# A change to a kernel

A Trainium2 kernel in raw Bass. Each change is traced through the code before it is run; then its result is given, and at the end why.

## The inputs

From the reference program:

~~~python
kernel_name = 'mk_flamingo_gated_d1_seqx_r8_9b2ece'
~~~

The reference program's inputs, by name, type and shape:

~~~text
x: float32 [2, 512, 128]
ctx_1024: float32 [2, 77, 128]
g_xattn: float32 [1]
g_ffn: float32 [1]
L0_xattn_Wq: float32 [128, 128]
L0_xattn_bq: float32 [128]
L0_xattn_Wk: float32 [128, 128]
L0_xattn_bk: float32 [128]
L0_xattn_Wv: float32 [128, 128]
L0_xattn_bv: float32 [128]
L0_ffn_w12: float32 [8, 512, 128]
L0_ffn_w3: float32 [8, 128, 256]
L0_ffn_gate_w: float32 [8, 128]
~~~

## The kernel

This version passes the check below. Parts that the changes do not touch are left out, as marked.

~~~python
import concourse.bass as bass
from concourse import mybir
from contextlib import ExitStack
F32 = mybir.dt.float32
F32R = mybir.dt.float32r
U32 = mybir.dt.uint32
ALU = mybir.AluOpType
ACT = mybir.ActivationFunctionType
AX = mybir.AxisListType
P = 128
B = 2
T = 4
TOK = P * T
D = 128
J = 77
E = 8
HALVES = 2 * E
WCOL = 3 * P
EPS = 1e-5
SCALE = float(D) ** -0.5
# ... lines 21 to 27 stand in the diff
RING = 8
SHORT = 4
DOWN_LAG = 8
SPLIT = 4
LOW_BY_VECTOR = STEPS - 1
# ... lines 33 to 47 stand in the diff
    x_rows = x.rearrange("b (p i) d -> b p i d", i=T)
    out_rows = out.rearrange("b (p i) d -> b p i d", i=T)
    with ExitStack() as ctx:
        def sb(name, shape, dt=F32):
            return ctx.enter_context(nc.sbuf_tensor(name, shape, dt))
        def bank(name):
            return ctx.enter_context(nc.psum_tensor(name, [P, 512], F32))
        def sem(name):
            return ctx.enter_context(nc.semaphore(name))
        par_a = sb("par_a", [P, COLS_A])
        par_q = sb("par_q", [P, D])
        par_b = sb("par_b", [P, COLS_B])
        w_raw = sb("w_raw", [P, HALVES, WCOL])
# ... lines 61 to 67 stand in the diff
        table_load = sb("table_load", [P, T])
        number = sb("number", [P, T, 2, E])
        sel = sb("sel", [2 * E, E])
        pick = sb("pick", [P, E, P], F32R)
        gates = sb("gates", [P, 2])
        half_gate = sb("half_gate", [P, 2])
        gate_pair = sb("gate_pair", [P, 2, E], F32R)
        wq_sum = sb("wq_sum", [P, 1])
        wq_centred = sb("wq_centred", [P, D])
# ... lines 77 to 83 stand in the diff
        rstd = sb("rstd", [P, 2 * B, T])
        x_col = sb("x_col", [P, B, TOK])
        sim = sb("sim", [P, B, T, J])
# ... lines 87 to 93 stand in the diff
        x2 = sb("x2", [P, B, T, D])
        x2_n = sb("x2_n", [P, B, T, D])
# ... lines 96 to 109 stand in the diff
        spread_1 = sb("spread_1", [P, E, TOK])
        silu = sb("silu", [P, SHORT, TOK])
# ... lines 112 to 115 left out
        y_col = x_col
        y_rest = x_col[:, 0]
        y_out = x2_n
        H1 = [bank("H1a"), bank("H1b")]
        H2 = [bank("H2a"), bank("H2b")]
        PB = [bank("PBa"), bank("PBb")]
        Y = [bank("Ya"), bank("Yb")]
        H1.append(PB[0])
        H2.append(PB[1])
# ... lines 125 to 136 stand in the diff
            return tiles(banks[b][i], n)[:, i]
        s_x = [sem("x_landed0"), sem("x_landed1")]
        s_par_a, s_par_q, s_par_b = sem("params_a_landed"), sem("params_q_landed"), sem("params_b_landed")
        s_w = [sem(f"weights_landed{q}") for q in range(len(PIECES))]
        s_out = sem("out_written")
        s_scratch, s_spread = sem("probs_in_scratch"), [sem(f"probs_spread{q}") for q in range(E // 2)]
# ... lines 143 to 149 stand in the diff
        s_sim, s_top, s_exp = sem("sim_psum"), sem("top_ready"), sem("exp_ready")
        s_et, s_ec, s_o = sem("exp_transposed_psum"), sem("exp_columns_ready"), sem("attended_psum")
# ... lines 152 to 157 stand in the diff
        s_silu, s_glu, s_hid = sem("silu_ready"), sem("glu_ready"), sem("hidden_ready")
        s_hhi, s_hlo, s_hlo_v = sem("hidden_hi_ready"), sem("hidden_lo_ready"), sem("hidden_lo_ready_vector")
        s_y = sem("y_added")
        s_whi, s_wlo = sem("w_hi_ready"), sem("w_lo_ready")
        s_yc, s_yt, s_fin = sem("y_columns_ready"), sem("y_transposed_psum"), sem("result_ready")
        block = ctx.enter_context(nc.Block())
        @block.sync
        def _(sp):
            sp.dma_start(x_in[:, 0], x_rows[0]).then_inc(s_x[0], 16)
            sp.dma_start(par_q[:], params_q).then_inc(s_par_q, 16)
            sp.dma_start(par_b[:], params_b).then_inc(s_par_b, 16)
            sp.dma_start(x_in[:, 1], x_rows[1]).then_inc(s_x[1], 16)
# ... lines 170 to 177 left out
            for q in range(E // 2):
                sp.dma_start(spread_1[:, 2 * q:2 * q + 2],
                             scratch[2 * q:2 * q + 2].unsqueeze(0).broadcast_to([P, 2, TOK])).then_inc(s_spread[q], 16)
            sp.wait_ge(s_fin, 1)
            sp.dma_start(out_rows[0], y_out[:, 0]).then_inc(s_out, 16)
            for half, rows in enumerate(HALF_TILES):
                sp.wait_ge(s_fin, 2 + 2 * half)
                sp.dma_start(out_rows[1][:, rows], y_out[:, 1, rows]).then_inc(s_out, 16)
# ... lines 186 to 199 stand in the diff
                               op=ALU.add).then_inc(s_const, 1)
            pool.wait_ge(s_const, 7)
            pool.tensor_copy(pick[0:2 * E], sel[:].unsqueeze(2).broadcast_to([2 * E, E, P])).then_inc(s_const, 1)
            def power(k, batch, which_tiles):
                pool.wait_ge(s_var, k + 1)
                pool.tensor_tensor(out=rstd[:, batch, which_tiles], in0=var_eps[:, batch, which_tiles],
                                   in1=minus_half[:, which_tiles], op=ALU.pow).then_inc(s_rstd, 1)
            def w_low(h):
                pool.wait_ge(s_whi, h + 1)
                pool.tensor_tensor(out=w_lo[:, h], in0=w_raw[:, h], in1=w_hi[:, h], op=ALU.subtract).then_inc(s_wlo, 1)
            def low_part(s):
# ... lines 211 to 213 left out
                pool.tensor_tensor(out=hid_lo[:, s % RING], in0=hid[:, s % SHORT], in1=hid_hi[:, s % RING],
                                   op=ALU.subtract).then_inc(s_hlo, 1)
            gate_w = par_b[:, C_GATE:C_GATE + E]
            pool.wait_ge(s_par_b, 16)
            pool.tensor_copy(gate_pair[:, 0], gate_w).then_inc(s_gp, 1)
# ... lines 219 to 231 stand in the diff
                w_low(h)
            power(4, 3, slice(0, T))
# ... lines 234 to 239 left out
            for s in range(6, STEPS):
# ... lines 241 to 243 left out
        def _(act):
            act.dma_start(par_a[:], params_a).then_inc(s_par_a, 16)
            act.wait_ge(s_const, 2)
            act.activation(table_load[:], minus_half[:], ACT.Exp)
            def w_high(h):
                if h == 0 or PIECE_OF[h] != PIECE_OF[h - 1]:
                    act.wait_ge(s_w[PIECE_OF[h]], 16)
                act.activation(w_hi[:, h], w_raw[:, h], ACT.Copy).then_inc(s_whi, 1)
            def x_columns(b):
                act.wait_ge(s_xt, b + 1)
                act.activation(x_col[:, b], ps_x[b][:], ACT.Copy).then_inc(s_xc, 1)
            def exps(b, i, tops):
                act.wait_ge(s_top, tops)
                act.activation(e_row[:, b, i], sim[:, b, i], ACT.Exp, bias=top[:, b, i:i + 1],
                               accum_out=e_sum[:, b, i:i + 1]).then_inc(s_exp, 1)
            def exp_columns(b, k, first, n):
                cols = slice(first * P, (first + n) * P)
                act.wait_ge(s_et, k + 1)
                act.activation(e_col[:, b, cols], ps_e[b][first][0:J, cols], ACT.Copy).then_inc(s_ec, 1)
            def x2_high(b, k, cols):
                act.wait_ge(s_x2t, k + 1)
# ... lines 265 to 271 stand in the diff
                    act.activation(prob_col[:], ps_prob[b][:], ACT.Copy).then_inc(s_pc, 1)
                else:
                    act.activation(prob_row[:], ps_prob[b][0:E], ACT.Copy).then_inc(s_pc, 1)
            def bring(g):
                e = g - E
                act.wait_ge(s_spread[e // 2], 16)
                act.wait_ge(s_hid, 2 * g - 2)
                act.activation(PB[g % 2][:], spread_1[:, e], ACT.Copy).then_inc(s_pb1, 1)
            act.wait_ge(s_kps, 1)
            act.activation(k_col[:], ps_k[:, 0:B * J], ACT.Identity, bias=par_a[:, C_BK:C_BK + 1]).then_inc(s_k, 1)
            act.wait_ge(s_aps, 1)
            act.activation(a_col[:], ps_a[:, 0:B * J], ACT.Copy, scale=SCALE).then_inc(s_a, 1)
            x_columns(0)
            act.wait_ge(s_cps, 1)
# ... lines 286 to 301 stand in the diff
            exps(1, 0, T + 1)
            exps(1, 1, T + 1)
            w_high(5)
            x2_high(0, 1, HALF_COLS[1])
# ... lines 306 to 311 stand in the diff
                    act.wait_ge(s_glu, s - SHORT + 1)
                act.activation(silu[:, s % SHORT], H1[bank_of(s)][:], ACT.Silu).then_inc(s_silu, 1)
            def hidden_high(s):
# ... lines 315 to 317 left out
                act.activation(hid_hi[:, s % RING], hid[:, s % SHORT], ACT.Copy).then_inc(s_hhi, 1)
            for s in range(STEPS):
                silu_step(s)
                for g in range(E, HALVES):
# ... lines 322 to 334 stand in the diff
                    for i in range(2 * (s - 8), 2 * (s - 8) + 2):
                        act.activation(x2_n[:, 1, i], x2[:, 1, i], ACT.Identity, bias=shift_n[:, i:i + 1],
                                       scale=rstd[:, 3, i:i + 1]).then_inc(s_xn, 1)
                if s == 11:
                    x2_high(1, 2, slice(0, TOK))
                if s == 14:
                    gap(1)
                if s == 17:
                    prob_columns(1)
# ... lines 344 to 350 stand in the diff
            act.wait_ge(s_yt, 1)
            act.wait_ge(s_y, STEPS - SPLIT + 2)
            act.activation(y_rest[:, HALF_COLS[1]], ps_rest[:, HALF_COLS[1]], ACT.Copy).then_inc(s_yc, 1)
        @block.vector
        def _(dve):
            links = [0]
            def note(instruction):
                links[0] += 1
                instruction.then_inc(s_chain, 1)
            def all_noted():
                dve.wait_ge(s_chain, links[0])
            def chain(instruction):
                note(instruction)
                all_noted()
            dve.memset(zeros_r[:].bitcast(F32), 0.0).then_inc(s_zeros, 1)
            dve.memset(prob_pair[:].rearrange("p i m -> p (i m)").bitcast(F32), 0.0).then_inc(s_zeros, 1)
            def part_stats(k, i, rows):
                note(dve.bn_stats(stats[:, k, i], rows))
            def variances(k, which_tiles):
                all_noted()
                for i in range(which_tiles.start, which_tiles.stop):
                    note(dve.bn_aggr(moments[:, k, i], stats[:, k, i]))
                all_noted()
                dve.tensor_tensor(var_eps[:, k, which_tiles], moments[:, k, which_tiles, 1], eps[:, which_tiles],
                                  ALU.add).then_inc(s_var, 1)
            def sim_tile(b, i):
                note(dve.scalar_tensor_tensor(out=sim[:, b, i], in0=tile_of(ps_sim, b, i, J),
                                              scalar=rstd[:, b, i:i + 1], in1=c_all[:, b], op0=ALU.mult, op1=ALU.add))
            def top_tiles(b, which_tiles, link):
# ... lines 380 to 395 stand in the diff
                                             op1=ALU.mult).then_inc(s_xn, 1)
            def x2_low(b, k, cols):
                dve.wait_ge(s_xhi, k + 1)
# ... lines 399 to 434 stand in the diff
                if s >= RING:
                    dve.wait_ge(s_hid, s - RING + 1)
                dve.tensor_tensor(glu[:, s % RING], silu[:, s % SHORT], H2[bank_of(s)][:], ALU.mult).then_inc(s_glu, 1)
            def hidden_step(s):
                dve.wait_ge(s_glu, s + 1)
                if s < HALVES:
                    dve.wait_ge(s_pb, s // 2 + 1)
                else:
                    dve.wait_ge(s_pb1, s // 2 + 1 - E)
                if s >= SHORT:
                    dve.wait_ge(s_hlo, s - SHORT + 1)
                dve.tensor_tensor(hid[:, s % SHORT], glu[:, s % RING], PB[s // 2 % 2][:], ALU.mult).then_inc(s_hid, 1)
            all_tiles = slice(0, T)
            dve.wait_ge(s_par_q, 16)
            chain(dve.reduce_sum(wq_sum[:], par_q[:], AX.X))
            dve.scalar_tensor_tensor(out=wq_centred[:], in0=wq_sum[:].broadcast_to([P, D]), scalar=-1.0 / D, in1=par_q[:],
                                     op0=ALU.mult, op1=ALU.add).then_inc(s_wq, 1)
            dve.wait_ge(s_x[0], 16)
            for i in range(T):
                part_stats(0, i, x_in[:, 0, i])
            dve.wait_ge(s_const, 4)
            variances(0, all_tiles)
# ... lines 457 to 462 stand in the diff
            sim_tile(0, 0)
            dve.wait_ge(s_sim, 2)
            sim_tile(0, 1)
            top_tiles(0, slice(0, 1), links[0] - 1)
            dve.wait_ge(s_sim, 3)
            sim_tile(0, 2)
            top_tiles(0, slice(1, 2), links[0] - 1)
            dve.wait_ge(s_sim, 4)
# ... lines 471 to 483 stand in the diff
            dve.wait_ge(s_o, 2)
            residual_tile(0, 1)
            dve.wait_ge(s_chain, links[0] - 1)
            part_stats(B, 0, x2[:, 0, 0])
# ... lines 488 to 527 stand in the diff
                    residual_tile(1, 1)
                if s == 4:
                    residual_tile(1, 2)
                    residual_tile(1, 3)
                    all_noted()
                    part_stats(B + 1, 0, x2[:, 1, 0])
                    part_stats(B + 1, 1, x2[:, 1, 1])
                if s == 5:
# ... lines 536 to 542 stand in the diff
                    dve.scalar_tensor_tensor(out=shift_n[:], in0=moments[:, B + 1, :, 0], scalar=-1.0, in1=rstd[:, B + 1],
                                             op0=ALU.mult, op1=ALU.mult).then_inc(s_nmr, 1)
                if s == 11:
                    x2_low(1, 2, slice(0, TOK))
                if s == 13:
                    best_two(1)
                if s == 14:
                    places(1)
                if s == 15:
                    probabilities(1)
# ... lines 553 to 560 stand in the diff
            dve.tensor_tensor(hid_lo[:, s % RING], hid[:, s % SHORT], hid_hi[:, s % RING].bitcast(F32),
                              ALU.subtract).then_inc(s_hlo_v, 1)
            dve.wait_ge(s_yt, 2)
            for rows in HALF_TILES:
                dve.tensor_tensor(y_out[:, 1, rows], x2[:, 1, rows], tiles(ps_fin[1])[:, rows], ALU.add).then_inc(s_fin, 1)
            dve.wait_ge(s_yt, 3)
            dve.wait_ge(s_fin, 3)
            dve.tensor_tensor(y_out[:, 1, rows], y_out[:, 1, rows], tiles(ps_fin[2])[:, rows], ALU.add).then_inc(s_fin, 1)
        @block.tensor
        def _(pe):
            def keep_warm(passes, bank_):
                zeros = zeros_r[:].unsqueeze(1).broadcast_to([P, TOK // P, P])
                for _ in range(passes):
                    pe.matmul(tiles(bank_), zeros_r[:], zeros, start=True, stop=True)
# ... lines 575 to 606 stand in the diff
                bank_ = (H1, H2)[part][bank_of(s)]
                weights_ = (w_lo if low else w_hi)[:, h, part * P:(part + 1) * P]
                return pe.matmul(bank_[:, cols], weights_, x_part[:, b, cols], start=start, stop=stop,
                                 skip_group_check=True)
            def up(s):
# ... lines 612 to 616 left out
                if s >= 3:
                    pe.wait_ge(s_glu, s - 2 if s < 5 else s - 1)
                for part, ready in enumerate((s_h1, s_h2)):
                    up_part(s, part, False, x2_hi, start=True)
                    up_part(s, part, False, x2_lo)
                    up_part(s, part, True, x2_hi, stop=True).then_inc(ready, 1)
# ... lines 623 to 628 stand in the diff
            def down(s, cols=slice(0, TOK), rest=False):
                b, h = divmod(s, HALVES)
                bank_ = ps_rest if rest else Y[b]
                first = s == STEPS - SPLIT if rest else h == 0
                w3 = slice(2 * P, 3 * P)
# ... lines 634 to 637 left out
                pe.matmul(bank_[:, cols], w_hi[:, h, w3], hid_hi[:, s % RING, cols], start=first, stop=False,
                          skip_group_check=True)
                pe.matmul(bank_[:, cols], w_hi[:, h, w3], hid_lo[:, s % RING, cols], start=False, stop=False,
                          skip_group_check=True)
                return pe.matmul(bank_[:, cols], w_lo[:, h, w3], hid_hi[:, s % RING, cols], start=False, stop=True,
                                 skip_group_check=True)
# ... lines 644 to 650 stand in the diff
            ctx_col = par_a[:, C_CTX:C_CTX + B * J]
            pe.wait_ge(s_par_a, 16)
            pe.matmul(ps_k[:, 0:B * J], par_a[:, C_WK:C_WK + D], ctx_col, start=True, stop=True).then_inc(s_kps, 1)
            pe.wait_ge(s_const, 3)
            x_transposes(0)
            pe.wait_ge(s_k, 1)
            pe.wait_ge(s_wq, 1)
# ... lines 658 to 672 stand in the diff
                pe.wait_ge(s_exp, i + 1)
                return exp_transpose(0, i)
            exp_transpose_0(0).then_inc(s_et, 1)
            exp_transpose_0(1).then_inc(s_et, 1)
            pe.wait_ge(s_v, 1)
# ... lines 678 to 689 stand in the diff
            last.then_inc(s_sim, 1)
            x2_transpose(0, 0)
            x2_transpose(0, 1).then_inc(s_x2t, 1)
# ... lines 693 to 702 stand in the diff
            x2_transpose(0, 2)
            x2_transpose(0, 3).then_inc(s_x2t, 1)
            pe.wait_ge(s_xlo, 1)
# ... lines 706 to 713 stand in the diff
                up_part(0, part, True, x2_hi, second)
# ... lines 715 to 721 stand in the diff
                up_part(1, part, True, x2_hi, second, stop=True).then_inc(ready, 1)
            for s in range(STEPS):
                if s >= 2:
                    up(s)
                if s == 1:
                    pe.wait_ge(s_exp, 2 * T)
                    for i in range(T):
                        last = exp_transpose(1, i)
                    last.then_inc(s_et, 1)
                if s == 2:
                    pe.wait_ge(s_ec, 4)
# ... lines 733 to 739 stand in the diff
                    if spread_step(g) == s:
# ... lines 741 to 743 left out
                if s == 10:
                    for i in range(T):
                        last = x2_transpose(1, i)
# ... lines 747 to 753 stand in the diff
                    y_transposes(0, y_col[:, 0], slice(0, T))
            for s in range(STEPS - DOWN_LAG, STEPS - SPLIT):
                down(s).then_inc(s_y, 1)
            for s in range(STEPS - SPLIT, STEPS):
                last = down(s, HALF_COLS[0])
            last.then_inc(s_y, 1)
            pe.wait_ge(s_glu, STEPS)
            for s in range(STEPS - SPLIT, STEPS):
                last = down(s, HALF_COLS[1], rest=True)
                if s == STEPS - 2:
                    y_transposes(1, y_col[:, 1], slice(0, T))
            last.then_inc(s_y, 1)
            y_transposes(2, y_rest, HALF_TILES[1])
def kernel(x, ctx_1024, g_xattn, g_ffn, L0_xattn_Wq, L0_xattn_bq, L0_xattn_Wk, L0_xattn_bk, L0_xattn_Wv,
           L0_xattn_bv, L0_ffn_w12, L0_ffn_w3, L0_ffn_gate_w):
    import numpy as np
    import concourse.bacc as bacc
    from concourse.bass_utils import run_bass_kernel_spmd
    keys = [
        L0_xattn_Wk, np.reshape(np.transpose(ctx_1024, (2, 0, 1)), (D, B * J)),
        np.reshape(L0_xattn_bk, (D, 1)), np.reshape(L0_xattn_bq, (D, 1)),
    ]
# ... lines 776 to 782 stand in the diff
    w3 = np.transpose(np.reshape(L0_ffn_w3, (E, D, 2, P)), (3, 0, 2, 1))
    weights = np.concatenate([np.reshape(w12, (P, HALVES, 2 * P)), np.reshape(w3, (P, HALVES, P))], axis=2)
    arrays = {
        "x": np.ascontiguousarray(x),
        "params_a": np.ascontiguousarray(np.concatenate(keys, axis=1)),
        "params_q": np.ascontiguousarray(np.transpose(L0_xattn_Wq)),
        "params_b": np.ascontiguousarray(np.concatenate(others, axis=1)),
        "weights": np.ascontiguousarray(weights),
# ... lines 791 to 794 left out
    out = nc.dram_tensor("out", (B, TOK, D), F32, kind="ExternalOutput").ap()
# ... lines 796 to 799 left out
~~~

## The check

Each version is built for the chip and then run in the instruction-level simulator with its race detector on. The run must end, and the outputs must be finite and agree with the reference within bounds. A version can fail by a data race, a semaphore race, a deadlock, NaN or inf, wrong values, a read of memory that it has not written, or a refusal by the build. The simulator fills memory that was never written with NaN and refuses most reads of bytes that still belong to an earlier tile.

## Change 1, to the kernel above

~~~diff
--- before.py
+++ after.py
@@ -21,7 +21,8 @@
 C_WK, C_CTX, C_BK, C_BQ = 0, D, D + B * J, D + B * J + 1
 COLS_A = C_BQ + 1
 C_WV, C_GATE, C_GX, C_GF, C_BV = 0, D, D + E, D + E + 1, D + E + 2
-COLS_B = C_BV + D
+COLS_B = C_BV + 1
+DX = D + E
 PIECES = (2, 2, 4, 4, 4)
 PIECE_OF = [q for q, n in enumerate(PIECES) for _ in range(n)]
 STEPS = B * HALVES
@@ -33,15 +34,17 @@
 HALF_COLS = [slice(0, TOK // 2), slice(TOK // 2, TOK)]
 HALF_TILES = [slice(0, T // 2), slice(T // 2, T)]
 def hid_done(s):
-    if s < 5:
+    if s < 4:
         return 0
-    if s <= 18:
-        return s - 4
-    late = {19: 16, 20: 17, 21: 18, 22: 20, 23: 21}
-    return late.get(s, s - 2 if s < 27 else s - 1)
+    if s <= 16:
+        return s - 3
+    late = {17: 14, 18: 14, 19: 16, 20: 17, 21: 18, 22: 20, 23: 21, 24: 22, 25: 24, 26: 25, 27: 27}
+    return late.get(s, s)
+def high_done(s):
+    return hid_done(s - 1) if s < 29 else s
 def spread_step(g):
-    late = {0: 5, 1: 5, 8: 20, 9: 22, 10: 23, 11: 24, 12: 26, 13: 28, 14: 30, 15: 31}
-    return late.get(g, 2 * g + 4)
+    late = {0: 4, 1: 5, 8: 20, 9: 22, 10: 23, 11: 24, 12: 25, 13: 26, 14: 28, 15: 30}
+    return late.get(g, 2 * g + 3)
 def bank_of(s):
     return s if s < 3 else (s - 3) % 2
 def build(nc, x, params_a, params_q, params_b, weights, out, scratch):
@@ -61,7 +64,10 @@
         w_hi = sb("w_hi", [P, HALVES, WCOL], F32R)
         w_lo = sb("w_lo", [P, HALVES, WCOL], F32R)
         x_in = sb("x_in", [P, B, T, D])
-        ident = sb("ident", [P, P])
+        id_gate = sb("id_gate", [P, DX])
+        ident = id_gate[:, 0:D]
+        gate_c = id_gate[:, D:DX]
+        centre = sb("centre", [P, P])
         zeros_r = sb("zeros_r", [P, P], F32R)
         minus_half = sb("minus_half", [P, T])
         eps = sb("eps", [P, T])
@@ -77,7 +83,9 @@
         k_col = sb("k_col", [P, B * J])
         a_col = sb("a_col", [P, B * J])
         c_all = sb("c_all", [P, B, J])
-        v_row = sb("v_row", [J, B, D])
+        v_col = sb("v_col", [P, B * J])
+        v_row = sb("v_row", [J, B, DX])
+        xg = sb("xg", [P, T, E])
         stats = sb("stats", [P, 2 * B, T, 6])
         moments = sb("moments", [P, 2 * B, T, 2])
         var_eps = sb("var_eps", [P, 2 * B, T])
@@ -87,7 +95,6 @@
         top = sb("top", [P, B, T])
         e_row = sb("e_row", [P, B, T, J])
         e_sum = sb("e_sum", [P, B, T])
-        e_scale = sb("e_scale", [P, B, T])
         e_inv = sb("e_inv", [P, B, T])
         shift_n = sb("shift_n", [P, T])
         e_col = sb("e_col", [J, B, TOK])
@@ -96,14 +103,10 @@
         x2_hi = sb("x2_hi", [P, B, TOK], F32R)
         x2_lo = sb("x2_lo", [P, B, TOK], F32R)
         sc = sb("sc", [P, B, T, E])
-        best = sb("best", [P, B, T, E])
-        which = sb("which", [P, B, T, E], U32)
-        hot = sb("hot", [P, B, T, 2, E])
         diff = sb("diff", [P, B, T])
         half_tanh = sb("half_tanh", [P, B, T])
         p12 = sb("p12", [P, B, T, 2])
-        pr = sb("pr", [P, B, T, 2, E])
-        prob = sb("prob", [P, B, T, E])
+        prob_1 = sb("prob_1", [P, T, E])
         prob_pair = sb("prob_pair", [P, T, P], F32R)
         prob_col = sb("prob_col", [P, TOK], F32R)
         prob_row = sb("prob_row", [E, TOK])
@@ -125,12 +128,20 @@
         def tiles(b_, n=D):
             return b_[:, 0:T * n].rearrange("p (i n) -> p i n", n=n)
         ps_k, ps_a, ps_c, ps_v = H1[0], H1[1], H2[0], H2[1]
+        ps_vc, ps_g, ps_xg = H2[1], Y[1][:, 0:E], PB[1]
         ps_x = [PB[0], Y[1]]
         ps_sim = [[PB[1], Y[0], H1[0], H1[1]], [Y[1]] * T]
         ps_e = [[PB[0], H1[0], PB[0], PB[0]], [Y[1]] * T]
         ps_o = [[H1[1], H2[0], Y[0], H2[1]], [Y[1]] * T]
         ps_x2 = [[PB[1], PB[1], PB[0], PB[0]], [Y[1]] * T]
-        ps_gate, ps_prob = [Y[0], Y[1]], [Y[0], Y[1]]
+        ps_gate, ps_prob = Y[1], [Y[0], Y[1]]
+        room = [Y[b][:, 160:] for b in range(B)]
+        best = [r[:, 0:32].rearrange("p (i e) -> p i e", e=E) for r in room]
+        which = [r[:, 32:64].bitcast(U32).rearrange("p (i e) -> p i e", e=E) for r in room]
+        hot = [r[:, 64:128].rearrange("p (i r e) -> p i r e", r=2, e=E) for r in room]
+        pr = [r[:, 128:192].rearrange("p (i r e) -> p i r e", r=2, e=E) for r in room]
+        prob_0 = room[0][:, 192:224].rearrange("p (i e) -> p i e", e=E)
+        gap_0 = room[0][:, 224:228]
         ps_rest = H1[bank_of(STEPS - 2)]
         ps_fin = [Y[0], H2[bank_of(STEPS - 2)], H1[bank_of(STEPS - 1)]]
         def tile_of(banks, b, i, n=D):
@@ -143,7 +154,9 @@
         s_const, s_zeros, s_gates, s_gp = sem("pool_consts"), sem("zeros_ready"), sem("gates_ready"), sem("gate_pair_ready")
         s_kps, s_k, s_wq = sem("k_psum"), sem("k_ready"), sem("wq_centred_ready")
         s_aps, s_a, s_cps, s_c = sem("a_psum"), sem("a_ready"), sem("c_psum"), sem("c_ready")
-        s_vps, s_v = sem("v_psum"), sem("v_ready")
+        s_vcps, s_vc, s_vps, s_v = sem("v_columns_psum"), sem("v_columns_ready"), sem("v_psum"), sem("v_ready")
+        s_centre, s_gps, s_g = sem("centre_ready"), sem("gate_psum"), sem("gate_ready")
+        s_xgps, s_xg, s_sc0 = sem("x_gate_psum"), sem("x_gate_ready"), sem("scores_ready0")
         s_chain = sem("vector_chain")
         s_var, s_rstd = sem("variance_ready"), sem("rstd_ready")
         s_xt, s_xc = sem("x_transposed_psum"), sem("x_columns_ready")
@@ -152,6 +165,7 @@
         s_xn, s_nmr = sem("x2_normed_ready"), sem("minus_mean_rstd_ready")
         s_x2t, s_xhi, s_xlo = sem("x2_transposed_psum"), sem("x2_hi_ready"), sem("x2_lo_ready")
         s_sc, s_diff, s_gap = sem("gate_scores_psum"), sem("score_gap_ready"), sem("gap_tanh_ready")
+        s_p12 = sem("two_probs_ready")
         s_pp, s_pt, s_pc = sem("prob_pair_ready"), sem("probs_transposed_psum"), sem("prob_columns_ready")
         s_h1, s_h2, s_pb = sem("h1_psum"), sem("h2_psum"), sem("probs_spread_psum")
         s_pb1 = sem("probs_brought_psum")
@@ -186,14 +200,16 @@
             sp.wait_ge(s_out, 16 * 3)
         @block.gpsimd
         def _(pool):
-            pool.memset(ident[:], 0.0).then_inc(s_const, 1)
+            pool.memset(ident, 0.0).then_inc(s_const, 1)
             pool.memset(minus_half[:], -0.5).then_inc(s_const, 1)
             pool.wait_ge(s_const, 2)
-            pool.affine_select(out=ident[:], in_=ident[:], compare_op=ALU.not_equal, fill=1.0, base=0,
+            pool.affine_select(out=ident, in_=ident, compare_op=ALU.not_equal, fill=1.0, base=0,
                                pattern=[[-1, P]], channel_multiplier=1).then_inc(s_const, 1)
             pool.memset(eps[:], EPS).then_inc(s_const, 1)
             pool.iota(number[:], pattern=[[0, T], [0, 2], [1, E]], base=0, channel_multiplier=0,
                       allow_small_or_imprecise_dtypes=True).then_inc(s_const, 1)
+            pool.wait_ge(s_const, 3)
+            pool.tensor_scalar(centre[:], ident, -1.0 / D, None, ALU.add).then_inc(s_centre, 1)
             pool.memset(pick[:].rearrange("p e m -> p (e m)").bitcast(F32), 0.0).then_inc(s_const, 1)
             pool.wait_ge(s_const, 6)
             pool.tensor_tensor(out=sel[:], in0=ident[0:2 * E, 0:E], in1=ident[0:2 * E, E:2 * E],
@@ -219,13 +235,13 @@
             pool.wait_ge(s_gp, 1)
             pool.tensor_tensor(out=gate_pair[:, 1], in0=gate_w, in1=gate_pair[:, 0], op=ALU.subtract).then_inc(s_gp, 1)
             power(0, 0, slice(0, T))
+            power(1, 1, slice(0, T))
             w_low(0)
             w_low(1)
             pool.wait_ge(s_gates, 1)
             pool.tensor_scalar(half_gate[:, 0:1], gates[:, 1:2], 0.5, None, ALU.mult).then_inc(s_gp, 1)
             pool.tensor_scalar(half_gate[:, 1:2], gates[:, 1:2], -0.5, None, ALU.mult).then_inc(s_gp, 1)
-            power(1, 2, HALF_TILES[0])
-            power(2, 1, slice(0, T))
+            power(2, 2, HALF_TILES[0])
             power(3, 2, HALF_TILES[1])
             pool.wait_ge(s_xn, T)
             for h in range(2, 11):
@@ -265,7 +281,12 @@
                 act.activation(x2_hi[:, b, cols], ps_x2[b][2 * k % T][:, cols], ACT.Copy).then_inc(s_xhi, 1)
             def gap(b):
                 act.wait_ge(s_diff, b + 1)
-                act.activation(half_tanh[:, b], diff[:, b], ACT.Tanh, scale=0.5).then_inc(s_gap, 1)
+                act.activation(half_tanh[:, b], diff[:, b], ACT.Tanh, scale=-0.5).then_inc(s_gap, 1)
+                act.wait_ge(s_gp, 4)
+                act.wait_ge(s_gap, b + 1)
+                for r in range(2):
+                    act.activation(p12[:, b, :, r], half_tanh[:, b], ACT.Identity, bias=half_gate[:, 0:1],
+                                   scale=half_gate[:, 1 - r:2 - r]).then_inc(s_p12, 1)
             def prob_columns(b):
                 act.wait_ge(s_pt, b + 1)
                 if b == 0:
@@ -286,16 +307,20 @@
             act.activation(c_all[:].rearrange("p b j -> p (b j)"), ps_c[:, 0:B * J], ACT.Copy, scale=SCALE).then_inc(s_c, 1)
             act.wait_ge(s_par_b, 16)
             act.activation(gates[:], par_b[:, C_GX:C_GX + 2], ACT.Tanh).then_inc(s_gates, 1)
+            act.wait_ge(s_vcps, 1)
+            act.activation(v_col[:], ps_vc[:, 0:B * J], ACT.Identity, bias=par_b[:, C_BV:C_BV + 1]).then_inc(s_vc, 1)
             w_high(0)
-            w_high(1)
             exps(0, 0, 1)
             exps(0, 1, 2)
             exp_columns(0, 0, 0, 1)
             exp_columns(0, 1, 1, 1)
             exps(0, 2, 3)
             exps(0, 3, 4)
+            act.wait_ge(s_xgps, 1)
+            act.activation(xg[:].rearrange("p i e -> p (i e)"), ps_xg[:, 0:T * E], ACT.Copy).then_inc(s_xg, 1)
             exp_columns(0, 2, 2, 2)
             x_columns(1)
+            w_high(1)
             for h in range(2, 5):
                 w_high(h)
             x2_high(0, 0, HALF_COLS[0])
@@ -306,6 +331,7 @@
             exps(1, 2, T + 2)
             exps(1, 3, T + 2)
             act.activation(table_load[:], minus_half[:], ACT.Silu)
+            exp_columns(1, 3, 0, T)
             def silu_step(s):
                 act.wait_ge(s_h1, s + 1)
                 if s >= SHORT:
@@ -322,13 +348,12 @@
                     if spread_step(g) == s:
                         bring(g)
                 if s == 0:
-                    exp_columns(1, 3, 0, T)
                     gap(0)
                 if 6 + s < HALVES:
                     w_high(6 + s)
-                if s == 4:
+                if s == 3:
                     prob_columns(0)
-                for j in range(hid_done(s - 2) if s >= 2 else 0, hid_done(s - 1) if s >= 1 else 0):
+                for j in range(high_done(s - 1) if s else 0, high_done(s) if s else 0):
                     hidden_high(j)
                 if s in (8, 9):
                     act.wait_ge(s_nmr, 1)
@@ -344,7 +369,7 @@
                 if s == 24:
                     act.wait_ge(s_y, HALVES)
                     act.activation(y_col[:, 0], Y[0][:], ACT.Copy).then_inc(s_yc, 1)
-            for j in range(hid_done(STEPS - 2), STEPS):
+            for j in range(high_done(STEPS - 1), STEPS):
                 hidden_high(j)
             act.wait_ge(s_y, STEPS - SPLIT + 1)
             act.activation(y_col[:, 1], Y[1][:], ACT.Copy).then_inc(s_yc, 1)
@@ -380,16 +405,17 @@
                 dve.wait_ge(s_chain, link)
                 dve.tensor_reduce(top[:, b, which_tiles], sim[:, b, which_tiles], AX.X, ALU.max,
                                   negate=True).then_inc(s_top, 1)
-            def scales(b, which_tiles):
-                n = which_tiles.stop - which_tiles.start
-                chain(dve.reciprocal(e_inv[:, b, which_tiles], e_sum[:, b, which_tiles]))
-                note(dve.tensor_tensor(e_scale[:, b, which_tiles], e_inv[:, b, which_tiles],
-                                       gates[:, 0:1].broadcast_to([P, n]), ALU.mult))
+            def inverses(b, which_tiles):
+                note(dve.reciprocal(e_inv[:, b, which_tiles], e_sum[:, b, which_tiles]))
             def residual_tile(b, i):
-                note(dve.scalar_tensor_tensor(out=x2[:, b, i], in0=tile_of(ps_o, b, i), scalar=e_scale[:, b, i:i + 1],
-                                              in1=x_in[:, b, i], op0=ALU.mult, op1=ALU.add))
+                rows = ps_o[0][i][:, 0:D] if b == 0 else tile_of(ps_o, b, i)
+                note(dve.scalar_tensor_tensor(out=x2[:, b, i], in0=rows, scalar=e_inv[:, b, i:i + 1], in1=x_in[:, b, i],
+                                              op0=ALU.mult, op1=ALU.add))
+            def score_0(i):
+                dve.scalar_tensor_tensor(out=sc[:, 0, i], in0=ps_o[0][i][:, D:DX], scalar=e_inv[:, 0, i:i + 1], in1=xg[:, i],
+                                         op0=ALU.mult, op1=ALU.add).then_inc(s_sc0, 1)
             def normalise_half(half):
-                dve.wait_ge(s_rstd, 2 + 2 * half)
+                dve.wait_ge(s_rstd, 3 + half)
                 for i in range(2 * half, 2 * half + 2):
                     dve.scalar_tensor_tensor(out=x2_n[:, 0, i], in0=x2[:, 0, i], scalar=moments[:, B, i, 0:1],
                                              in1=rstd[:, B, i:i + 1].broadcast_to([P, D]), op0=ALU.subtract,
@@ -399,36 +425,41 @@
                 dve.tensor_tensor(x2_lo[:, b, cols], ps_x2[b][2 * k % T][:, cols], x2_hi[:, b, cols].bitcast(F32),
                                   ALU.subtract).then_inc(s_xlo, 1)
             def best_two(b):
-                dve.wait_ge(s_sc, b + 1)
-                pair = tiles(ps_gate[b], 2 * E).rearrange("p i (r e) -> p i e r", e=E)
-                chain(dve.tensor_reduce(sc[:, b], pair, AX.X, ALU.add))
+                if b == 1:
+                    dve.wait_ge(s_sc, 1)
+                    pair = tiles(ps_gate, 2 * E).rearrange("p i (r e) -> p i e r", e=E)
+                    note(dve.tensor_reduce(sc[:, 1], pair, AX.X, ALU.add))
+                    all_noted()
+                else:
+                    dve.wait_ge(s_sc0, T)
                 for i in range(T):
-                    note(dve.max(best[:, b, i], sc[:, b, i]))
+                    note(dve.max(best[b][:, i], sc[:, b, i]))
                 all_noted()
-                dve.tensor_tensor(diff[:, b], best[:, b, :, 1], best[:, b, :, 0], ALU.subtract).then_inc(s_diff, 1)
+                if b == 0:
+                    chain(dve.tensor_reduce(gap_0, best[0][:, :, 0:2], AX.X, ALU.subtract))
+                    dve.tensor_tensor(diff[:, 0], gap_0, rstd[:, B], ALU.mult).then_inc(s_diff, 1)
+                else:
+                    dve.tensor_reduce(diff[:, 1], best[1][:, :, 0:2], AX.X, ALU.subtract).then_inc(s_diff, 1)
             def places(b):
                 for i in range(T):
-                    note(dve.max_index(which[:, b, i], best[:, b, i], sc[:, b, i]))
+                    note(dve.max_index(which[b][:, i], best[b][:, i], sc[:, b, i]))
                 all_noted()
-                note(dve.tensor_tensor(hot[:, b], number[:], which[:, b, :, 0:2].unsqueeze(3).broadcast_to([P, T, 2, E]),
+                note(dve.tensor_tensor(hot[b], number[:], which[b][:, :, 0:2].unsqueeze(3).broadcast_to([P, T, 2, E]),
                                        ALU.is_equal))
             def probabilities(b):
-                dve.wait_ge(s_gap, b + 1)
-                dve.wait_ge(s_gp, 4)
-                for r in range(2):
-                    note(dve.scalar_tensor_tensor(out=p12[:, b, :, r], in0=half_tanh[:, b],
-                                                  scalar=half_gate[:, 1 - r:2 - r],
-                                                  in1=half_gate[:, 0:1].broadcast_to([P, T]), op0=ALU.mult, op1=ALU.add))
+                dve.wait_ge(s_p12, 2 * b + 2)
                 all_noted()
-                chain(dve.tensor_tensor(pr[:, b], hot[:, b], p12[:, b].unsqueeze(3).broadcast_to([P, T, 2, E]), ALU.mult))
+                chain(dve.tensor_tensor(pr[b], hot[b], p12[:, b].unsqueeze(3).broadcast_to([P, T, 2, E]), ALU.mult))
+                both = pr[b].rearrange("p i r e -> p i e r")
                 if b == 0:
-                    note(dve.tensor_tensor(prob_pair[:, :, 0:E], pr[:, b, :, 0], pr[:, b, :, 1], ALU.add))
-                    note(dve.tensor_tensor(prob[:, b], pr[:, b, :, 0], pr[:, b, :, 1], ALU.add))
+                    with nc.allow_low_precision(reason="the rounded part; the rest goes to the other half of the pair"):
+                        note(dve.tensor_reduce(prob_pair[:, :, 0:E], both, AX.X, ALU.add))
+                    note(dve.tensor_reduce(prob_0, both, AX.X, ALU.add))
                     all_noted()
-                    dve.tensor_tensor(prob_pair[:, :, E:2 * E], prob[:, b], prob_pair[:, :, 0:E].bitcast(F32),
+                    dve.tensor_tensor(prob_pair[:, :, E:2 * E], prob_0, prob_pair[:, :, 0:E].bitcast(F32),
                                       ALU.subtract).then_inc(s_pp, 1)
                 else:
-                    dve.tensor_tensor(prob[:, b], pr[:, b, :, 0], pr[:, b, :, 1], ALU.add).then_inc(s_pp, 1)
+                    dve.tensor_reduce(prob_1[:], both, AX.X, ALU.add).then_inc(s_pp, 1)
             def glu_step(s):
                 dve.wait_ge(s_silu, s + 1)
                 dve.wait_ge(s_h2, s + 1)
@@ -457,6 +488,9 @@
             dve.wait_ge(s_x[1], 16)
             for i in range(T):
                 part_stats(1, i, x_in[:, 1, i])
+            variances(1, all_tiles)
+            dve.wait_ge(s_gps, 1)
+            dve.tensor_copy(gate_c, ps_g).then_inc(s_g, 1)
             dve.wait_ge(s_c, 1)
             dve.wait_ge(s_rstd, 1)
             dve.wait_ge(s_sim, 1)
@@ -471,13 +505,12 @@
             sim_tile(0, 3)
             top_tiles(0, slice(2, 3), links[0] - 1)
             top_tiles(0, slice(3, 4), links[0])
-            dve.wait_ge(s_par_b, 16)
+            dve.wait_ge(s_gates, 1)
             dve.wait_ge(s_vps, 1)
-            dve.tensor_tensor(v_row[:], ps_v[0:J, 0:B * D].rearrange("p (b n) -> p b n", n=D),
-                              par_b[0:J, C_BV:C_BV + D].unsqueeze(1).broadcast_to([J, B, D]), ALU.add).then_inc(s_v, 1)
-            dve.wait_ge(s_gates, 1)
+            dve.tensor_scalar(v_row[:], ps_v[0:J, 0:B * DX].rearrange("p (b n) -> p b n", n=DX), gates[0:J, 0:1], None,
+                              ALU.mult).then_inc(s_v, 1)
             dve.wait_ge(s_exp, 2)
-            scales(0, HALF_TILES[0])
+            inverses(0, HALF_TILES[0])
             all_noted()
             dve.wait_ge(s_o, 1)
             residual_tile(0, 0)
@@ -488,40 +521,46 @@
             dve.wait_ge(s_chain, links[0] - 1)
             part_stats(B, 1, x2[:, 0, 1])
             variances(B, HALF_TILES[0])
-            variances(1, all_tiles)
             dve.wait_ge(s_exp, T)
-            scales(0, HALF_TILES[1])
+            inverses(0, HALF_TILES[1])
+            dve.wait_ge(s_o, 2)
+            dve.wait_ge(s_xg, 1)
+            score_0(0)
+            score_0(1)
             all_noted()
             dve.wait_ge(s_o, 3)
             residual_tile(0, 2)
             residual_tile(0, 3)
-            normalise_half(0)
             all_noted()
             part_stats(B, 2, x2[:, 0, 2])
+            normalise_half(0)
             part_stats(B, 3, x2[:, 0, 3])
             variances(B, HALF_TILES[1])
+            score_0(2)
+            score_0(3)
             x2_low(0, 0, HALF_COLS[0])
-            dve.wait_ge(s_rstd, 3)
+            normalise_half(1)
+            dve.wait_ge(s_rstd, 2)
             dve.wait_ge(s_sim, 5)
             sim_tile(1, 0)
             sim_tile(1, 1)
             top_tiles(1, HALF_TILES[0], links[0])
-            normalise_half(1)
+            x2_low(0, 1, HALF_COLS[1])
             sim_tile(1, 2)
             sim_tile(1, 3)
             top_tiles(1, HALF_TILES[1], links[0])
-            x2_low(0, 1, HALF_COLS[1])
             dve.wait_ge(s_const, 5)
             best_two(0)
+            places(0)
             for s in range(STEPS):
+                if s >= 28:
+                    hidden_step(s - 1)
                 glu_step(s)
                 if s == 0:
-                    places(0)
-                if s == 1:
                     probabilities(0)
                 if s == 3:
                     dve.wait_ge(s_exp, 2 * T)
-                    scales(1, all_tiles)
+                    inverses(1, all_tiles)
                     dve.wait_ge(s_o, 4)
                     all_noted()
                     residual_tile(1, 0)
@@ -536,7 +575,7 @@
                     part_stats(B + 1, 2, x2[:, 1, 2])
                     part_stats(B + 1, 3, x2[:, 1, 3])
                     variances(B + 1, all_tiles)
-                for j in range(hid_done(s - 1) if s else 0, hid_done(s)):
+                for j in range(hid_done(s - 1) if s else 0, hid_done(s) if s < 28 else 0):
                     hidden_step(j)
                 if s == 7:
                     dve.wait_ge(s_rstd, 5)
@@ -553,8 +592,7 @@
                 if s == 26:
                     dve.wait_ge(s_yt, 1)
                     dve.tensor_tensor(y_out[:, 0], x2[:, 0], tiles(ps_fin[0]), ALU.add).then_inc(s_fin, 1)
-            for j in range(hid_done(STEPS - 1), STEPS):
-                hidden_step(j)
+            hidden_step(STEPS - 1)
             s = LOW_BY_VECTOR
             dve.wait_ge(s_hhi, s + 1)
             dve.wait_ge(s_y, s - RING + 1)
@@ -575,32 +613,34 @@
             def x_transposes(b):
                 pe.wait_ge(s_x[b], 16)
                 for i in range(T):
-                    last = pe.transpose(tiles(ps_x[b])[:, i], x_in[:, b, i], ident[:])
+                    last = pe.transpose(tiles(ps_x[b])[:, i], x_in[:, b, i], ident)
                 last.then_inc(s_xt, 1)
             def score(b, i):
                 return pe.matmul(tile_of(ps_sim, b, i, J), x_col[:, b, i * P:(i + 1) * P],
                                  a_col[:, b * J:(b + 1) * J], start=True, stop=True)
             def exp_transpose(b, i):
-                return pe.transpose(tile_of(ps_e, b, i)[0:J], e_row[:, b, i], ident[:])
+                return pe.transpose(tile_of(ps_e, b, i)[0:J], e_row[:, b, i], ident)
             def attend(b, i):
-                return pe.matmul(tile_of(ps_o, b, i), e_col[:, b, i * P:(i + 1) * P], v_row[:, b], start=True, stop=True)
+                n = DX if b == 0 else D
+                rows = ps_o[0][i][:, 0:DX] if b == 0 else tile_of(ps_o, b, i)
+                return pe.matmul(rows, e_col[:, b, i * P:(i + 1) * P], v_row[:, b, 0:n], start=True, stop=True)
             def x2_transpose(b, i):
                 pe.wait_ge(s_xn, b * T + i + 1)
-                return pe.transpose(tile_of(ps_x2, b, i), x2_n[:, b, i], ident[:])
-            def gate_scores(b, which_tiles):
-                for i in range(which_tiles.start, which_tiles.stop):
-                    gate = tiles(ps_gate[b], 2 * E)[:, i]
+                return pe.transpose(tile_of(ps_x2, b, i), x2_n[:, b, i], ident)
+            def gate_scores():
+                for i in range(T):
+                    gate = tiles(ps_gate, 2 * E)[:, i]
                     cols = slice(i * P, (i + 1) * P)
-                    pe.matmul(gate, x2_hi[:, b, cols], gate_pair[:].rearrange("p r e -> p (r e)"), start=True, stop=False)
-                    last = pe.matmul(gate[:, 0:E], x2_lo[:, b, cols], gate_pair[:, 0], start=False, stop=True)
+                    pe.matmul(gate, x2_hi[:, 1, cols], gate_pair[:].rearrange("p r e -> p (r e)"), start=True, stop=False)
+                    last = pe.matmul(gate[:, 0:E], x2_lo[:, 1, cols], gate_pair[:, 0], start=False, stop=True)
                 return last
             def prob_transposes(b):
                 pe.wait_ge(s_pp, b + 1)
                 for i in range(T):
                     if b == 0:
-                        last = pe.transpose(tiles(ps_prob[b])[:, i], prob_pair[:, i].bitcast(F32), ident[:])
+                        last = pe.transpose(tiles(ps_prob[b])[:, i], prob_pair[:, i].bitcast(F32), ident)
                     else:
-                        last = pe.transpose(tiles(ps_prob[b])[0:E, i], prob[:, b, i], ident[:])
+                        last = pe.transpose(tiles(ps_prob[b])[0:E, i], prob_1[:, i], ident)
                 last.then_inc(s_pt, 1)
             def up_part(s, part, low, x_part, cols=slice(0, TOK), start=False, stop=False):
                 b, h = divmod(s, HALVES)
@@ -623,6 +663,7 @@
             def spread(g):
                 if g == 0:
                     pe.wait_ge(s_pc, 1)
+                    pe.wait_ge(s_glu, 3)
                 if g >= 2:
                     pe.wait_ge(s_hid, 2 * g - 2)
                 pe.matmul(PB[g % 2][:], pick[:, g], prob_col[:], start=True, stop=True).then_inc(s_pb, 1)
@@ -644,7 +685,7 @@
             def y_transposes(k, columns, rows):
                 pe.wait_ge(s_yc, k + 1)
                 for i in range(rows.start, rows.stop):
-                    last = pe.transpose(tiles(ps_fin[k])[:, i], columns[:, i * P:(i + 1) * P], ident[:])
+                    last = pe.transpose(tiles(ps_fin[k])[:, i], columns[:, i * P:(i + 1) * P], ident)
                 last.then_inc(s_yt, 1)
             pe.wait_ge(s_zeros, 1)
             keep_warm(6, Y[0])
@@ -658,15 +699,18 @@
             pe.matmul(ps_a[:, 0:B * J], wq_centred[:], k_col[:], start=True, stop=True).then_inc(s_aps, 1)
             pe.matmul(ps_c[:, 0:B * J], par_a[:, C_BQ:C_BQ + 1].broadcast_to([P, P]), k_col[:],
                       start=True, stop=True).then_inc(s_cps, 1)
-            keep_warm(1, Y[0])
+            pe.wait_ge(s_par_b, 16)
+            pe.matmul(ps_vc[:, 0:B * J], par_b[:, C_WV:C_WV + D], ctx_col, start=True, stop=True).then_inc(s_vcps, 1)
+            pe.wait_ge(s_centre, 1)
+            pe.matmul(ps_g, centre[:], par_b[:, C_GATE:C_GATE + E], start=True, stop=True).then_inc(s_gps, 1)
             pe.wait_ge(s_xc, 1)
             pe.wait_ge(s_a, 1)
             for i in range(T):
                 score(0, i).then_inc(s_sim, 1)
-            x_transposes(1)
-            pe.wait_ge(s_par_b, 16)
+            pe.wait_ge(s_vc, 1)
+            pe.wait_ge(s_g, 1)
             for b in range(B):
-                last = pe.matmul(ps_v[0:J, b * D:(b + 1) * D], ctx_col[:, b * J:(b + 1) * J], par_b[:, C_WV:C_WV + D],
+                last = pe.matmul(ps_v[0:J, b * DX:(b + 1) * DX], v_col[:, b * J:(b + 1) * J], id_gate[:],
                                  start=True, stop=True)
             last.then_inc(s_vps, 1)
             def exp_transpose_0(i):
@@ -678,12 +722,16 @@
             for i in range(2):
                 pe.wait_ge(s_ec, i + 1)
                 attend(0, i).then_inc(s_o, 1)
+            for i in range(T):
+                last = pe.matmul(ps_xg[:, i * E:(i + 1) * E], x_col[:, 0, i * P:(i + 1) * P], gate_c, start=True, stop=True)
+            last.then_inc(s_xgps, 1)
             exp_transpose_0(2)
             exp_transpose_0(3).then_inc(s_et, 1)
+            x_transposes(1)
             pe.wait_ge(s_ec, 3)
             attend(0, 2)
             attend(0, 3).then_inc(s_o, 1)
-            keep_warm(2, PB[0])
+            keep_warm(1, PB[0])
             pe.wait_ge(s_xc, 2)
             for i in range(T):
                 last = score(1, i)
@@ -693,10 +741,12 @@
             first, second = HALF_COLS
             pe.wait_ge(s_wlo, 1)
             pe.wait_ge(s_xhi, 1)
+            pe.wait_ge(s_sc0, 2)
             for part in range(2):
                 up_part(0, part, False, x2_hi, first, start=True)
                 up_part(0, part, True, x2_hi, first)
             pe.wait_ge(s_wlo, 2)
+            pe.wait_ge(s_sc0, 4)
             for part in range(2):
                 up_part(1, part, False, x2_hi, first, start=True)
                 up_part(1, part, True, x2_hi, first)
@@ -706,8 +756,6 @@
             for part in range(2):
                 up_part(0, part, False, x2_lo, first, stop=True)
                 up_part(1, part, False, x2_lo, first, stop=True)
-            pe.wait_ge(s_gp, 2)
-            gate_scores(0, HALF_TILES[0])
             pe.wait_ge(s_xhi, 2)
             for part in range(2):
                 up_part(0, part, False, x2_hi, second, start=True)
@@ -715,7 +763,6 @@
             pe.wait_ge(s_xlo, 2)
             for part, ready in enumerate((s_h1, s_h2)):
                 up_part(0, part, False, x2_lo, second, stop=True).then_inc(ready, 1)
-            gate_scores(0, HALF_TILES[1]).then_inc(s_sc, 1)
             for part, ready in enumerate((s_h1, s_h2)):
                 up_part(1, part, False, x2_hi, second, start=True)
                 up_part(1, part, False, x2_lo, second)
@@ -733,7 +780,7 @@
                     for i in range(T):
                         last = attend(1, i)
                     last.then_inc(s_o, 1)
-                if s == 4:
+                if s == 3:
                     prob_transposes(0)
                     pe.wait_ge(s_const, 8)
                 for g in range(E):
@@ -747,7 +794,8 @@
                     last.then_inc(s_x2t, 1)
                 if s == 12:
                     pe.wait_ge(s_xlo, 3)
-                    gate_scores(1, slice(0, T)).then_inc(s_sc, 1)
+                    pe.wait_ge(s_gp, 2)
+                    gate_scores().then_inc(s_sc, 1)
                 if s == 16:
                     prob_transposes(1)
                 if s == 25:
@@ -776,7 +824,7 @@
     others = [
         L0_xattn_Wv, np.transpose(L0_ffn_gate_w),
         np.broadcast_to(np.reshape(g_xattn, (1, 1)), (D, 1)), np.broadcast_to(np.reshape(g_ffn, (1, 1)), (D, 1)),
-        np.broadcast_to(np.reshape(L0_xattn_bv, (1, D)), (D, D)),
+        np.reshape(L0_xattn_bv, (D, 1)),
     ]
     w12 = np.reshape(L0_ffn_w12, (E, 2, 2, P, D))
     w12 = np.transpose(w12, (4, 0, 2, 1, 3))
~~~

### Trace

1. The diff in order.
 - Constants: `COLS_B` shrinks, `DX` = 136.
 - Schedules: `hid_done`, `high_done` and `spread_step` change.
 - SBUF: `id_gate`, `centre`, `v_col`, `xg` and `prob_1` are new; `v_row` widens; `best`, `which`, `hot`, `pr` and `prob` leave SBUF.
 - PSUM: `room` is Y[b] columns 160 up; `ps_vc` H2[1], `ps_g` Y[1], `ps_xg` PB[1].
 - Semaphores: centre, gps, g, vcps, vc, xgps, xg, sc0, p12.
 - Pool: `centre`, and `power` reordered.
 - ACT: `v_col`, `xg`, `p12`; `w_high(1)` and `exp_columns(1,3)` moved.
 - DVE: `inverses`, `score_0`, reduces, reordered tail.
 - PE: the new products, `x_transposes(1)` later, batch 0 gate matmuls removed.
 - Host: bv becomes a column.

2. Is the algebra kept? `centre` = I - 1/128 is symmetric, so `gate_c` is the gate minus its mean. `v_col` = Wv.T ctx + bv; multiplied by `id_gate` it gives V and V·gate_c. `v_row` carries the tanh gate, so `e_inv` replaces `e_scale`. `score_0` = attended·gate_c/e_sum + x·gate_c, which is the centred x2 score before rstd. Positive rstd keeps the ranking, and `gap_0 * rstd[:, B]` restores the gap. A subtract reduce over two gives best0-best1; scale -0.5 restores the sign. `p12` r=0 takes scale -0.5g and bias 0.5g, as before. The algebra agrees.

3. Are the new operands legal? The PSUM page of the Trainium skill allows one PSUM tensor input per VectorE instruction and 4-byte writes. `hot`: SBUF number, PSUM which. `pr`: PSUM hot, SBUF p12. The `prob_pair` rest: PSUM prob_0, SBUF. `max_index`: PSUM best, SBUF sc. The old two-input add of `pr` halves would have had two PSUM inputs, and it is now a one-input reduce. The F32R reduce sits under `allow_low_precision`. Room ends at 160+228 = 388 of 512. `ps_v` needs 272 columns. The subtract reduce is a form on which the skill does not say.

4. Does `room` clash with other users of Y? In Y[0], sim tile 1 ends at column 154 and attended tile 2 at 136. PE's attend(0,2) precedes s_o 3; the next PE write is `prob_transposes(0)`, behind s_pp 1, whose producer follows every scratch read. In Y[1], DVE writes at s=13..15 after s_sc 1; the gate matmuls waited on s_xlo 3, which itself follows s_xhi 3. The next PE write waits on s_pp 2. No bank collision remains there.

5. Early banks. `ps_g` in Y[1] is copied before s_g, awaited before `ps_v`, hence before `x_transposes(1)`. `ps_vc` H2[1] is freed by s_vc, then `ps_v` by s_v. `ps_xg` enters PB[1] after s_ec 2, so sim_tile(0,0) is long read. x2_transpose(0,0) overwrites it only after s_xn, issued by DVE after its s_xg wait. Closed by `dve.wait_ge(s_xg, 1)`.

6. Can up products overwrite attended columns? Tiles 0..3 sit in H1[1], H2[0], Y[0], H2[1]. up_part(0) writes H1[0], H2[0] after s_sc0 2; up_part(1) writes H1[1], H2[1] after s_sc0 4. The residual reads are noted and waited for before those scores. Both new waits cover their banks.

7. Producers of small data: `centre` waits s_const 3 on Pool and PE waits s_centre. `e_inv` for tiles 0,1 is under all_noted; tiles 2,3 too, before `score_0(2)`. `best_two(0)` waits s_sc0 4 before reading `sc`. rstd[:, B] is complete at s_rstd 4 in `normalise_half(1)`.

8. Do the power indices match? Variances now run (0),(1),(B first),(B second), giving s_var 1..4; powers 0..3 match. `normalise_half` waits 3 and 4; sim of batch 1 needs 2. Pool reaches power(2) only after w_low(1), needing s_whi 2. ACT's w_high(1) follows s_xgps, s_et 3 and s_xt 2. Those rest on s_v, s_exp 4 and x_in, none on s_rstd 3. No cycle.

9. ACT's `exp_columns(1, 3, 0, T)` before the loop waits s_et 4, produced at PE s=1. PE before that needs s_xhi 2, s_xlo 2, s_sc0 4 and s_exp 8, all from earlier ACT and DVE work. Then gap(0) gets s_diff 1 from before DVE's loop and s_gp 4 from Pool before power(2). DVE s=0 gets s_p12 2. PE s=3 gets s_pp 1; ACT s=3 gets s_pt 1. It runs.

10. Spread(0) moves to step 4. bank_of(2)=2 makes PB[0], PB[1] the up banks of step 2. up(4) waits only s_glu 2, so could spread(0) overwrite them? `pe.wait_ge(s_glu, 3)` was added there and orders it after silu 2 and glu 2. Spread(1) follows on the same queue.

11. Hidden schedule. s=4: hidden 0 needs s_pb 1, PE step 4. s=8: hidden 4 needs s_pb 3, step 7, and s_hlo 1 from Pool after high(0) at ACT step 5. s=16: hidden 12 needs s_pb 7, step 15. s=19: hidden 14,15 need s_pb 8, step 17. s=22: hidden 18 needs s_pb1 2, bring(9) at 22, which waits s_hid 16, met at 19. s=25: hidden 22 needs bring(11) at 24. s=27: hidden 26 needs bring(13) at 26, which waits s_hid 24, met at 25.

12. Tail. hidden 27 precedes glu 28, needs s_hlo 24, high(23) at ACT 26. hidden 28 needs bring(14) at 28 and high(24) at 27. hidden 30 before glu 31 needs bring(15) at 30, waiting s_hid 28. high(28) at ACT 29 waits s_hid 29, issued before glu 29; high(30) at 31 likewise. hidden 31 and high(31) follow the loops. Every index occurs once. Part of `low_part` and of `down` is left out; the ring waits for s_y s-RING+1 are met by down(s-8) at PE step s.

13. Space: removed SBUF tensors plus 508 bytes of `par_b` exceed the additions. s_sc now has one increment, and the single wait asks for 1.

14. Weighing. No race, cycle or unwritten read was found. The riskiest new access is spread(0) into PB[0] after step 2's use of it, closed by `pe.wait_ge(s_glu, 3)`. A small doubt stays on the subtract reduce and the PSUM outputs of max and max_index. The forecast is that the version passes.

Verdict before the run: it passes the check (chance of passing: 80 in 100).

### Result

The version passed the check. It also gave the right result on a Trainium2 chip.

## Why change 1 passed

A near version failed with a data race:

~~~text
PsumBankConflict: PSUM bank conflict (core 0): Activation READ(H2b) and the earlier PE WRITE(H2b) both use PSUM bank 3, partitions 0-31, and nothing orders them: the earlier instruction is PE instruction #15 and engine Activation is only synchronized with PE instructions through #14.
Prior Instruction I-993 :  PE Matmult wait:S[centre_ready]>=1 out=[dt.float32@H2b_set+256:[[512, 128], [1, 8]]] in=[dt.float32@par_b_set+128:[[139, 128], [1, 8]], dt.float32@centre_set:[[128, 128], [1, 128]]] start_tensor_calc=True stop_tensor_calc=True tile_size=(128, 128) tile_position=(0, 0)  update:S[gate_psum]++1
[cut]
~~~

From that version to this one:

~~~diff
--- before.py
+++ after.py
@@ -129,5 +129,5 @@
             return b_[:, 0:T * n].rearrange("p (i n) -> p i n", n=n)
         ps_k, ps_a, ps_c, ps_v = H1[0], H1[1], H2[0], H2[1]
-        ps_vc, ps_g, ps_xg = H2[1], H2[1][:, 2 * P:2 * P + E], PB[1]
+        ps_vc, ps_g, ps_xg = H2[1], Y[1][:, 0:E], PB[1]
         ps_x = [PB[0], Y[1]]
         ps_sim = [[PB[1], Y[0], H1[0], H1[1]], [Y[1]] * T]
~~~

The weak place is the pair of early products. PE writes `ps_vc` (H2b), waits `s_centre`, then writes `ps_g`. ACT reads `ps_vc` into `v_col` after `act.wait_ge(s_vcps, 1)`, and nothing orders that read with the `ps_g` matmul. They are safe only in different banks, which `ps_vc, ps_g, ps_xg = H2[1], Y[1][:, 0:E], PB[1]` provides.

The near version had `H2[1][:, 2 * P:2 * P + E]`. Its message names PE #15, updating `gate_psum`, output at `H2b_set+256`, against an Activation read of H2b synchronised only through #14. That read is very likely the `v_col` one. Columns 0 to 153 and 256 to 263 are disjoint, but the Trainium skill's PSUM page makes the unit bank and 32-partition quadrant, whatever the columns. It measured such pairings as errors on the chip; the near version on a chip is not run.

In Y[1] the new write meets no open access. The four scores that follow use PB[1], Y[0], H1[0] and H1[1]. VectorE's `dve.tensor_copy(gate_c, ps_g)` waits `s_gps`. PE waits `s_vc` and `s_g` before `ps_v` returns to H2[1], and so before `x_transposes(1)` writes Y[1].

The trace in hindsight. The forecast was right. Step 5 came nearest: it puts `ps_g` in Y[1], copied before `s_g`, and has `ps_vc` in H2[1] freed by `s_vc`. It does not set ACT's unordered `ps_vc` read against the `ps_g` write, nor say that separate banks are what permits the overlap. Recounted: 272 columns for `ps_v`, room ending at 388. Step 12 relied partly on left-out lines of `low_part` and `down`, and said so. The pass in the simulator and on the chip settles the doubt about the subtract reduce and the PSUM outputs of `max` and `max_index`.

To carry over. When a change adds a small matmul next to a PSUM result that another engine may still be reading, compare banks and quadrants, not columns, and look for an order between the two, such as a wait by PE on that reader, unless the banks or quadrants differ.
